# A change to a kernel

A Trainium2 kernel in raw Bass. Each change is traced through the code before it is run; then its result is given, and at the end why.

## The inputs

From the reference program:

~~~python
kernel_name = 'mk_seq_postln_d2_jaxref_r8_6c1e16'
~~~

The reference program's inputs, by name, type and shape:

~~~text
L0_attn_x: float32 [4, 512, 512]
L0_attn_A_log: float32 [512, 16]
L0_attn_D: float32 [512]
L0_attn_x_proj_w: float32 [48, 512]
L0_attn_dt_proj_w: float32 [512, 16]
L0_attn_dt_proj_b: float32 [512]
L0_ffn_router_w: float32 [512, 16]
L0_ffn_router_b: float32 [16]
L0_ffn_router_bias: float32 [16]
L0_ffn_ew1: float32 [16, 512, 128]
L0_ffn_eb1: float32 [16, 128]
L0_ffn_ew2: float32 [16, 512, 128]
L0_ffn_eb2: float32 [16, 128]
L0_ffn_ew3: float32 [16, 128, 512]
L0_ffn_eb3: float32 [16, 512]
L0_ffn_sw1: float32 [512, 256]
L0_ffn_sb1: float32 [256]
L0_ffn_sw2: float32 [512, 256]
L0_ffn_sb2: float32 [256]
L0_ffn_sw3: float32 [256, 512]
L0_ffn_sb3: float32 [512]
L1_attn_w_q: float32 [512, 512]
L1_attn_w_k: float32 [512, 512]
L1_attn_w_v: float32 [512, 512]
L1_attn_w_o: float32 [512, 512]
L1_ffn_w1: float32 [1792, 512]
L1_ffn_w1_scale: float32 [14, 4]
L1_ffn_w3: float32 [1792, 512]
L1_ffn_w3_scale: float32 [14, 4]
L1_ffn_w2: float32 [512, 1792]
L1_ffn_w2_scale: float32 [4, 14]
~~~

## The kernel

This version passes the check below. Parts that the changes do not touch are left out, as marked.

~~~python
from contextlib import ExitStack
import numpy as np
# ... lines 3 to 8 stand in the diff
AX = mybir.AxisListType
P = 128
BATCH, SEQ, DIM = 4, 512, 512
TOK = BATCH * SEQ
KC = DIM // P
TILES = TOK // P
NB = 512
BLOCKS = TOK // NB
PER_BLOCK = NB // P
STATE, RANK = 16, 16
EXPERTS, GROUPS, INTER = 16, 4, 128
MLPS = EXPERTS + 2
TOP = 2
SORTED = TOP * TILES + EXPERTS - 1
WUP = 2 * KC * INTER
WN = WUP + DIM
HEADS, DK = 32, 16
# ... lines 26 to 36 left out
        self.eng, self.sem, self.base, self.n = eng, sem, 0, 0
# ... lines 38 to 43 left out
        self.start, self.per = self.base + self.n, per
# ... lines 45 to 48 left out
def clear(nc, sems):
    numbers = sorted(s.num for s in sems)
    with nc.Block() as block:
        @block.gpsimd
        def _(pool):
            first = numbers[0]
            for n, after in zip(numbers, numbers[1:] + [None]):
                if after != n + 1:
                    pool.sem_clear(range(first, n + 1))
                    first = after
def scoped(nc, ctx, tag, reused=False, side=None):
# ... lines 60 to 62 left out
    def sb(name, shape, dt=F32):
        return ctx.enter_context(nc.sbuf_tensor(f"{tag}_{name}", shape, dt, side=side))
    def ps(name, shape):
        return ctx.enter_context(nc.psum_tensor(f"{tag}_{name}", shape, F32))
    def sem(name):
        sems.append(ctx.enter_context(nc.semaphore(f"{tag}_{name}")))
        return sems[-1]
# ... lines 70 to 75 left out
        sb, _, sem = scoped(nc, ctx, tag)
        self.raw = sb("raw", [P, KC * DIM])
# ... lines 78 to 91 left out
def ssm(nc, a, g):
    with ExitStack() as ctx:
        sb, ps, sem = scoped(nc, ctx, "ssm", reused=True)
        GAP = 32
        ROWS = 2 * GAP + STATE
        AT_B, AT_C = slice(GAP, GAP + STATE), slice(2 * GAP, 2 * GAP + STATE)
        AT_LO, BOTH = slice(3 * GAP, 3 * GAP + STATE), slice(2 * GAP, 4 * GAP)
        RING = 4
        STEPS = BATCH * STATE
        LAST = KC - 1
# ... lines 102 to 111 left out
        zero = sb("zero", [P, DIM])
# ... lines 113 to 118 left out
        pos = g.X[:, 2 * KC:4 * KC, :].rearrange("p (s c) t -> p s c t", s=2)
# ... lines 120 to 125 left out
        da = ps("da", [P, 2, NB])
        cbc = ps("cbc", [P, NB])
        aux = ps("aux", [P, NB])
# ... lines 129 to 135 stand in the diff
        pos0_ready, rest0_ready, low0_ready, part0_ready = sem("pos0_ready"), sem("rest0_ready"), sem("low0_ready"), sem("part0_ready")
        dt0_ready, u0_ready = sem("dt0_ready"), sem("u0_ready")
        dbx00_ready = sem("dbx00_ready")
        b_in, c_in = [sem(f"b_in{k}") for k in range(RING)], [sem(f"c_in{k}") for k in range(RING)]
        dbx0_ready, dbx_ready, h_ready, hc_ready, hp_ready = sem("dbx0_ready"), sem("dbx_ready"), sem("h_ready"), sem("hc_ready"), sem("hp_ready")
        y_own, y_pool, y_read = sem("y_own"), sem("y_pool"), sem("y_read")
        da_ready, c_ready, skip_ready = sem("da_ready"), sem("c_ready"), sem("skip_ready")
        block = ctx.enter_context(nc.Block())
# ... lines 144 to 148 left out
        def _(sp):
            sp.dma_start(g.XT[:, :, 0:NB], a["xT"].rearrange("(c p) t -> p c t", p=P)[:, :, 0:NB]).then_inc(x_in[0], 16)
# ... lines 151 to 161 left out
            def store_rows(b):
                sp.wait_ge(rows_copied, b + 1)
                sp.dma_start(g.brow_dram[:, b, :], rows[AT_B, b % 2, :]).then_inc(stored[b % 2], 16)
                sp.dma_start(g.crow_dram[:, b, :], rows[AT_C, b % 2, :]).then_inc(stored[b % 2], 16)
            store_rows(0)
            for n in range(STEPS):
                b, m = n // STATE, n % STATE
                if m == 0:
                    sp.wait_ge(stored[b % 2], 32 * (b // 2 + 1))
# ... lines 171 to 176 left out
                    sp.wait_ge(hp_ready, n - RING + 1)
                sp.dma_start(cbs[:, n % RING, :], g.crow_dram[m, b].partition_broadcast(P)).then_inc(c_in[n % RING], 16)
                if n == 1:
# ... lines 180 to 190 stand in the diff
            nc.gpsimd.memset(zero[:], 0.0).then_inc(zeroed, 1)
            nc.gpsimd.memset(sel[:].bitcast(F32), 0.0).then_inc(consts, 1)
            nc.gpsimd.memset(c_parts[:].bitcast(F32), 0.0).then_inc(consts, 1)
            nc.gpsimd.memset(g.ident[:], 0.0).then_inc(consts, 1)
            pool.wait_ge(consts, 3)
            nc.gpsimd.affine_select(out=g.ident[:], in_=g.ident[:], compare_op=ALU.not_equal, fill=1.0, base=0,
                                    pattern=[[-1, P]], channel_multiplier=1).then_inc(consts, 1)
            pool.wait_ge(consts, 4)
            nc.gpsimd.affine_select(out=sel[AT_C], in_=sel[AT_C].bitcast(F32), compare_op=ALU.not_equal, fill=1.0, base=0,
                                    pattern=[[-1, STATE], [0, P]], channel_multiplier=1).then_inc(consts, 1)
            pool.wait_ge(consts, 5)
            nc.gpsimd.affine_select(out=sel[AT_LO], in_=sel[AT_LO].bitcast(F32), compare_op=ALU.not_equal, fill=1.0, base=0,
                                    pattern=[[-1, STATE], [0, P]], channel_multiplier=1).then_inc(consts, 1)
            pool.wait_ge(consts, 6)
            def scaled_x(b, c):
                pool.wait_ge(dt_ready, made(b, c))
                pool.wait_ge(x_in[b], 16)
# ... lines 208 to 245 left out
        def _(act):
# ... lines 247 to 282 left out
            def positive(b, c):
# ... lines 284 to 288 left out
                nc.scalar.activation(pos[:, b % 2, c, :], z_of(b, c), ACT.Relu,
                                     bias=dtb[:, c:c + 1]).then_inc(pos_ready if b else pos0_ready, 1)
# ... lines 291 to 340 left out
            for i in range(STEPS * KC):
# ... lines 342 to 351 left out
                nc.scalar.activation(da[:, i % 2, :], dt[:, b % 2, c, :], ACT.Exp,
                                     scale=minus_a[:, c, n % STATE:n % STATE + 1]).then_inc(da_ready, 1)
# ... lines 354 to 383 left out
        def _(dve):
# ... lines 385 to 420 left out
            def weigh(n, c):
                k = by_dve(n) + c
                dve.wait_ge(h_ready, KC * n + c + 1)
                dve.wait_ge(c_ready, n + 1)
                if k >= 2:
                    dve.wait_ge(y_own, k - 1)
                nc.vector.tensor_tensor(hc[:, k % 2, :], cbc[:], h[:, n % 2, c, :], ALU.mult).then_inc(hc_ready, 1)
# ... lines 428 to 470 left out
        def _(pe):
# ... lines 472 to 519 left out
            def gather(n, c):
                b, m = n // STATE, n % STATE
                if m == 0:
                    if b:
                        pe.wait_ge(y_read, KC * (b - 1) + c + 1)
                    else:
                        pe.wait_ge(mag_ready, KC + c + 1)
                        pe.wait_ge(pos_ready, made(1, c))
                if c == LAST:
                    pe.wait_ge(hp_ready, n + 1)
                    pe.matmul(y[:, c, :], g.ident[:], hp[:, n % 2, :], start=(m == 0),
                              stop=(m == STATE - 1)).then_inc(y_pool, 1)
                else:
                    k = by_dve(n) + c
                    pe.wait_ge(hc_ready, k + 1)
                    pe.matmul(y[:, c, :], g.ident[:], hc[:, k % 2, :], start=(m == 0),
                              stop=(m == STATE - 1)).then_inc(y_own, 1)
# ... lines 537 to 570 left out
def normalise_and_score(nc, a, g):
    with ExitStack() as ctx:
        sb, ps, sem = scoped(nc, ctx, "ln1", reused=True)
        RING, LAG = 4, 2
# ... lines 575 to 587 left out
        turned, x_ready, x_turned, hi_ready, lo_ready = (sem("turned"), sem("x_ready"), sem("x_turned"), sem("hi_ready"),
# ... lines 589 to 595 left out
        block = ctx.enter_context(nc.Block())
        @block.sync
        def _(sp):
            sp.dma_start(router[:], a["router_w"].rearrange("(c p) e -> p c e", p=P)).then_inc(router_in, 16)
            for dst, name in ((g.router_b, "router_b"), (g.router_bias, "router_bias"), (g.order, "order")):
                sp.dma_start(dst[:], a[name].partition_broadcast(P)).then_inc(g.router_in, 16)
            for s in range(2):
                sp.dma_start(g.raw[s][:], a["w123"][EXPERTS + s]).then_inc(g.shared_in[s], 16)
# ... lines 604 to 609 stand in the diff
        @block.gpsimd
        def _(pool):
            pool.memset(b3[:], 0.0).then_inc(b3_zero, 1)
# ... lines 613 to 615 left out
            pool.tensor_tensor(both[:, :, EXPERTS:PAIR], router[:], both[:, :, 0:EXPERTS].bitcast(F32),
                               ALU.subtract).then_inc(router_lo, 1)
            pool.memset(g.gate[:, EXPERTS:MLPS, :], 1.0).then_inc(gate_set, 1)
            pool.memset(g.gate[:, MLPS:PAIR, :], 0.0).then_inc(gate_set, 1)
            for s in range(2):
                pool.wait_ge(g.shared_in[s], 16)
                pool.tensor_scalar(g.wh[s][:], g.raw[s][:, 0:WN], 1.0, 0.0, ALU.mult, ALU.add).then_inc(g.shared_hi, 1)
                pool.wait_ge(g.shared_hi, s + 1)
                pool.tensor_tensor(g.wl[s][:], g.raw[s][:, 0:WN], g.wh[s][:].bitcast(F32),
                                   ALU.subtract).then_inc(g.shared_lo, 1)
# ... lines 626 to 723 left out
        def _(act):
            def high_part(m):
                act.wait_ge(x_turned, m + 1)
                nc.scalar.activation(g.XH[:, :, m * P:(m + 1) * P], pt[m % 2][:], ACT.Copy).then_inc(hi_ready, 1)
            def deviation(t):
                act.wait_ge(var_ready, t + 1)
                nc.scalar.activation(std[:, t:t + 1], mv[:, t, 1:2], ACT.Sqrt, bias=eps[:, 0:1]).then_inc(std_ready, 1)
            def copy_scores(b):
# ... lines 732 to 734 left out
                src = plT if b < BLOCKS - 1 else pr[0]
                nc.scalar.activation(lgT[b % 2][:], src[0:PAIR, :], ACT.Copy).then_inc(copied_T, 1)
            act.wait_ge(eps_ready, 1)
            nc.scalar.activation(unused[:], eps[:], ACT.Sqrt)
            for t in range(TILES + LAG):
                if t >= LAG:
                    high_part(t - LAG)
                if t < TILES:
                    deviation(t)
                if t >= 2 * PER_BLOCK and t % PER_BLOCK == 1:
# ... lines 745 to 761 stand in the diff
        rb = g.router_b
        rbias, order = g.router_bias, g.order
        taken = 0
        def spare(shape):
            nonlocal taken
            n = int(np.prod(shape[1:]))
            flat = g.sums[0:shape[0], taken:taken + n]
            taken += n
            names = [f"a{k}" for k in range(len(shape) - 1)]
            return flat.rearrange(f"p ({' '.join(names)}) -> p {' '.join(names)}", **dict(zip(names, shape[1:])))
# ... lines 772 to 775 left out
        gm, gm2, geq, gkey, g1, g2, keep, low = (spare(grouped) for _ in
                                                 ("gm", "gm2", "geq", "gkey", "g1", "g2", "keep", "low"))
        one, two, three_ = (sb(n, [P, TILES]) for n in ("one", "two", "three"))
        gT = sb("gT", [3 * PAIR, TOK], F32R)
        upper, ones = sb("upper", [P, P]), sb("ones", [P, P])
        steps, before, tile_no = spare([P, TILES]), spare([P, EXPERTS, EXPERTS]), spare([P, SORTED])
        held, start, end = (sb(n, [P, EXPERTS]) for n in ("held", "start", "end"))
        by_expert = [P, EXPERTS, TILES]
        inner, until, at_row = spare(by_expert), spare(by_expert), spare(by_expert)
        over, early = spare([P, EXPERTS, TILES]), spare([P, EXPERTS, EXPERTS])
# ... lines 786 to 791 stand in the diff
        hl = sb("hl", [P, 2, NB], F32R)
# ... lines 793 to 808 stand in the diff
        def _(sp):
            sp.dma_start(inner[:], a["inner"].partition_broadcast(P)).then_inc(loaded, 16)
# ... lines 811 to 822 stand in the diff
            nc.gpsimd.memset(ones[:], 1.0).then_inc(consts, 1)
# ... lines 824 to 845 stand in the diff
                                   g.XL[:, c, cols], c == 0, c == KC - 1)
                    mm.then_inc(ready, 1)
            def down(q):
                e = q // BLOCKS
                pe.wait_ge(hl_ready, q + 1)
                for j in range(PER_BLOCK):
# ... lines 852 to 857 stand in the diff
                        t = PER_BLOCK * q + j
                        pe.matmul(py[j][:], gT[:, t * P:(t + 1) * P], g.b3[:], start=True, stop=False)
                    three(pe, py[j][:], hh[:, q % 2, cols], hl[:, q % 2, cols], g.wh[e][:, WUP:], g.wl[e][:, WUP:],
                          e == 1, True).then_inc(y_ready, 1)
            def turn_gates(b):
                for j in range(PER_BLOCK):
                    t = b * PER_BLOCK + j
# ... lines 865 to 877 stand in the diff
            pe.wait_ge(placed, 1)
            turn_gates(2)
# ... lines 880 to 891 left out
        def _(act):
            def weigh(q):
                act.wait_ge(g_ready, q + 1)
                if q >= 2:
                    act.wait_ge(h_ready, q - 1)
                nc.scalar.activation(silu[:, q % 2, :], pg[q % 2][:], ACT.Silu,
                                     bias=g.raw[q // BLOCKS][:, WN:WN + 1]).then_inc(s_ready, 1)
            def high_part(q):
                act.wait_ge(h_ready, q + 1)
                if q >= 2:
                    act.wait_ge(y_ready, PER_BLOCK * (q - 1))
                nc.scalar.activation(hh[:, q % 2, :], h[:, q % 2, :], ACT.Copy).then_inc(hh_ready, 1)
            def gates(n, b):
                act.wait_ge(turned, n + 1)
# ... lines 906 to 916 stand in the diff
            weigh(3)
            gates(3, 2)
            for q in range(2, STEPS):
# ... lines 920 to 925 stand in the diff
            def hidden(q):
                dve.wait_ge(u_ready, q + 1)
# ... lines 928 to 930 left out
                nc.vector.scalar_tensor_tensor(out=h[:, q % 2, :], in0=pu[q % 2][:], scalar=g.raw[q // BLOCKS][:, WN + 1:WN + 2],
                                               in1=silu[:, q % 2, :], op0=ALU.add, op1=ALU.mult).then_inc(h_ready, 1)
            def low_part(q):
                dve.wait_ge(hh_ready, q + 1)
                nc.vector.tensor_tensor(hl[:, q % 2, :], h[:, q % 2, :], hh[:, q % 2, :].bitcast(F32),
                                        ALU.subtract).then_inc(hl_ready, 1)
            def gate_low(n, b):
                cols = slice(b * NB, (b + 1) * NB)
                dve.wait_ge(gate_hi, 2 * (n + 1))
                nc.vector.tensor_tensor(gT[2 * PAIR:3 * PAIR, cols], py[b][0:PAIR, :], gT[0:PAIR, cols].bitcast(F32),
                                        ALU.subtract).then_inc(gate_ready, 1)
            def along(x, n):
                return x.unsqueeze(2).to_broadcast([P, TILES, n])
            def do(ins):
                own.step(ins)
                own.settle()
# ... lines 947 to 998 left out
            do(nc.vector.tensor_reduce(held[:], over[:], AX.X, ALU.add))
            do(nc.vector.tensor_tensor(early[:], before[:], held[:].unsqueeze(1).to_broadcast([P, EXPERTS, EXPERTS]),
                                       ALU.mult))
            do(nc.vector.tensor_reduce(start[:], early[:], AX.X, ALU.add))
            do(nc.vector.tensor_tensor(end[:], start[:], held[:], ALU.add))
            do(nc.vector.tensor_scalar(start[:], start[:], float(P), None, ALU.mult))
            do(nc.vector.tensor_tensor(place[:], at_row[:].rearrange("p e t -> p t e"), start[:].unsqueeze(1).to_broadcast(full), ALU.add))
            for k, e in enumerate((e1, e2)):
                do(nc.vector.tensor_tensor(chosen[:], e[:], place[:], ALU.mult))
# ... lines 1008 to 1013 stand in the diff
                    dve.wait_ge(y_ready, PER_BLOCK * q + j + 1)
                    if q >= BLOCKS:
                        dve.wait_ge(y_added, PER_BLOCK * (q - BLOCKS) + j + 1)
                    base = g.X if q < BLOCKS else g.Y
                    nc.vector.tensor_tensor(g.Y[:, t, :], py[j][:], base[:, t, :], ALU.add).then_inc(y_added, 1)
# ... lines 1019 to 1022 left out
            do(nc.vector.tensor_tensor(past[:], end[0:1].unsqueeze(1).to_broadcast([1, SORTED, EXPERTS]),
                                       tile_no[0:1].unsqueeze(2).to_broadcast([1, SORTED, EXPERTS]), ALU.is_le))
            do(nc.vector.tensor_reduce(owner[:], past[:], AX.X, ALU.add))
            nc.vector.tensor_scalar(g.owner[:], owner[:], EXPERTS - 1.0, None, ALU.min).then_inc(owned, 1)
# ... lines 1027 to 1032 stand in the diff
            add(STEPS - 1)
def sorted_experts(nc, a, g):
    with ExitStack() as ctx:
        sb, ps, sem = scoped(nc, ctx, "exp", reused=True)
        YS = 4
        GU = 2 * INTER
        g.late_raw = sb("raw", [P, WN + 2])[:]
        raw = raw_slots(g)
        x = g.early_x + [sb(f"x{k}", [P, DIM]) for k in range(EARLY_X, XS)]
# ... lines 1042 to 1049 left out
        py = [ps(f"py{k}", [P, DIM]) for k in range(2)]
        x_in, w_in = g.x_in, g.w_in
        y_stored = [sem(f"y_stored{k}") for k in range(YS)]
        x_turned, xh_ready, xl_ready = sem("x_turned"), sem("xh_ready"), sem("xl_ready")
        up_hi, up_lo = sem("up_hi"), sem("up_lo")
        gu_ready, gu_copied, gu_turned = sem("gu_ready"), sem("gu_copied"), sem("gu_turned")
        s_ready, h_ready = sem("s_ready"), sem("h_ready")
        y_ready, y_copied = sem("y_ready"), sem("y_copied")
        block = ctx.enter_context(nc.Block())
        def arrived(eng, sems, j):
            eng.wait_ge(sems[j % len(sems)], 16 * (j // len(sems) + 1))
        def steps(stages):
            for n in range(SORTED + max(lag for lag, _ in stages)):
                for lag, do in stages:
                    if 0 <= n - lag < SORTED:
                        do(n - lag)
        @block.sync
        def _(sp):
            def load_w(j):
                if j >= RAWS:
# ... lines 1070 to 1091 stand in the diff
        def _(pool):
            def up_weights_hi(j):
                arrived(pool, w_in, j)
                if j >= 2:
# ... lines 1096 to 1102 stand in the diff
                arrived(pe, x_in, j)
                if j >= 2:
                    pe.wait_ge(xl_ready, j - 1)
                for c in range(KC):
                    mm = pe.transpose(pt[j % 2][:, c, :], x[j % XS][:, c * P:(c + 1) * P], g.ident[:])
                mm.then_inc(x_turned, 1)
# ... lines 1109 to 1134 left out
        def _(act):
# ... lines 1136 to 1140 left out
            def gate(j):
# ... lines 1142 to 1144 left out
                nc.scalar.activation(silu[j % 2][:], pr[j % 2][:, 0:INTER], ACT.Silu,
                                     bias=raw[j % RAWS][:, WN:WN + 1]).then_inc(s_ready, 1)
# ... lines 1147 to 1174 left out
SET = 4
PAIRS = SET // 2
ROWS = P // 2
QTILES = NB // P
TERMS = 3 * DK
def load_terms(queue, g, slot, w, which, done):
    unit, half = w // 2, w % 2
    for r, part in enumerate(((0, 0, 1), (0, 1, 0))[which]):
        src = g.qk_dram[which, part, unit, half * SET * DK:(half + 1) * SET * DK, :]
        for k in range(2):
            at = k * ROWS + r * DK
            queue.dma_start(slot[at:at + DK, :, :].bitcast(F32),
                            src.rearrange("(h k d) t -> k d h t", k=2, d=DK)[k]).then_inc(done, 16)
def load_select(queue, g, slot, done):
    for k in range(2):
        at = k * ROWS + TERMS
# ... lines 1191 to 1193 left out
def load_row_maxima(queue, g, slot, w, done):
    src = g.max_dram[w % 2].rearrange("(t r) q -> r t q", r=2 * SET)
    for k in range(2):
        at = k * ROWS + TERMS
# ... lines 1198 to 1200 left out
class FirstSets:
    LOADED = 3
    STEPS = 2 * QTILES
    def __init__(self, nc, ctx):
        sb, _, sem = scoped(nc, ctx, "early", side="right")
# ... lines 1206 to 1215 left out
        self.stored, self.v_stored = ([sem(f"{n}{k}") for k in range(2)] for n in ("stored", "v_stored"))
def normalise_and_project(nc, a, g):
    with ExitStack() as ctx:
        sb, ps, sem = scoped(nc, ctx, "proj")
        f = g.first
        LAG, GRING = 2, len(g.gathered)
# ... lines 1222 to 1225 left out
        std = sb("std", [P, TILES])
        rstd = sb("rstd", [P, TILES])
        eps = sb("eps", [P, 1])
# ... lines 1229 to 1235 stand in the diff
            low = sb(f"wl{k}", [P, KC, DIM], F32R)
            wl.append([low[:, c, :] for c in range(KC)])
        hi, lo = f.hi, f.lo
# ... lines 1239 to 1241 left out
        p_first = [ps(f"first{k}", [P, NB]) for k in range(2)]
# ... lines 1243 to 1245 left out
        w_hi, v_lo, w_lo, pads, product = sem("w_hi"), sem("v_lo"), sem("w_lo"), sem("pads"), sem("product")
        added, stats_ready, var_ready, std_ready = sem("added"), sem("stats_ready"), sem("var_ready"), sem("std_ready")
        eps_ready, rstd_ready, x_ready, x_turned = sem("eps_ready"), sem("rstd_ready"), sem("x_ready"), sem("x_turned")
        xh_ready, xl_ready = sem("xh_ready"), sem("xl_ready")
        hi_ready, lo_ready, v_ready = sem("hi_ready"), sem("lo_ready"), sem("v_ready")
        stored, v_stored = f.stored, f.v_stored
# ... lines 1252 to 1259 left out
        order = [("tile", t) for t in range(FIRST)]
# ... lines 1261 to 1306 left out
        block = ctx.enter_context(nc.Block())
# ... lines 1308 to 1351 left out
        def _(pool):
            def gather(t):
                if t >= GRING:
                    pool.wait_ge(added, TOP * (t - GRING + 1))
                for k in range(TOP):
                    nc.gpsimd.indirect_dma_start(rows[t % GRING][:, k, :], None, g.sorted_y,
                                                 bass.IndirectOffsetOnAxis(g.at[:, k, t:t + 1], 0)
                                                 ).then_inc(g.gathered[t % GRING], 16)
# ... lines 1360 to 1369 left out
        def _(pe):
# ... lines 1371 to 1380 left out
            def unit(u):
                kind, b, i = units[u]
# ... lines 1383 to 1406 left out
            def first(p):
# ... lines 1408 to 1413 left out
                for k in range(2):
                    at = slice(k * ROWS, k * ROWS + TERMS)
# ... lines 1416 to 1426 left out
        def _(act):
# ... lines 1428 to 1439 left out
            def unit(u):
                kind = units[u][0]
# ... lines 1442 to 1478 left out
        def _(dve):
            nc.vector.memset(eps[:], EPS).then_inc(eps_ready, 1)
            def v_weights_lo(c):
                dve.wait_ge(w_hi, c + 1)
                nc.vector.tensor_tensor(wl[V][c], raw[V][:, c, :], wh[V][:, c, :].bitcast(F32),
                                        ALU.subtract).then_inc(v_lo, 1)
            def weights_lo(k, c):
                dve.wait_ge(w_hi, KC * k + c + 1)
                nc.vector.tensor_tensor(wl[k][c], raw[k][:, c, :], wh[k][:, c, :].bitcast(F32),
                                        ALU.subtract).then_inc(w_lo, 1)
            def add_row(t, k):
                if k == 0:
                    dve.wait_ge(g.gathered[t % GRING], 16 * TOP * (t // GRING + 1))
                else:
                    dve.wait_ge(added, TOP * t + k)
# ... lines 1494 to 1496 left out
            def inverse_std(m):
                dve.wait_ge(std_ready, m + 1)
# ... lines 1499 to 1508 stand in the diff
                dve.wait_ge(added, TOP * (t + 1))
                nc.vector.bn_stats(stats[:, t, :], g.Y[:, t, :]).then_inc(stats_ready, 1)
            def low_part(m):
                dve.wait_ge(xh_ready, m + 1)
                cols = slice(m * P, (m + 1) * P)
                nc.vector.tensor_tensor(g.XL[:, :, cols], pt[m % 2][:], g.XH[:, :, cols].bitcast(F32),
                                        ALU.subtract).then_inc(xl_ready, 1)
# ... lines 1516 to 1563 left out
def attend(nc, a, g):
    with ExitStack() as ctx:
        sb, ps, sem = scoped(nc, ctx, "att")
        f = g.first
        SETS = BATCH * HEADS // SET
        RING = 5
# ... lines 1570 to 1572 left out
        USED = TERMS + 2 * SET
# ... lines 1574 to 1595 left out
        block = ctx.enter_context(nc.Block())
# ... lines 1597 to 1677 left out
        def _(pe):
# ... lines 1679 to 1688 left out
            def first(step, item):
# ... lines 1690 to 1697 left out
                at = slice(k * ROWS, k * ROWS + TERMS)
# ... lines 1699 to 1705 left out
            def second(step, pair):
# ... lines 1707 to 1715 left out
                for k in range(2):
                    at = slice(k * ROWS, k * ROWS + USED)
# ... lines 1718 to 1721 left out
            def weigh(step):
                s, kt = step // STEPS, step % STEPS
                if kt == 0:
                    pe.wait_ge(v_in[s % RING], 16 * (s // RING + 1))
                    if s:
                        pe.wait_ge(o_copied, s)
                pe.wait_ge(exp_done, 2 * step + 2)
                for j in range(SET):
                    mm = pe.matmul(p_out[VPAD * j:VPAD * (j + 1), :], v[s % RING][:, kt, VPAD * j:VPAD * (j + 1)],
                                   prob[step % 2][:, j, :], start=(kt == 0), stop=(kt == STEPS - 1))
                mm.then_inc(pv_done, 1)
# ... lines 1733 to 1764 left out
        def _(act):
            def exps(step, pair):
# ... lines 1767 to 1770 left out
                nc.scalar.activation(prob[step % 2][:, js, :], p_second[second_place(step, pair) % 2][:], ACT.Exp,
                                     scale=DK ** -0.5).then_inc(exp_done, 1)
# ... lines 1773 to 1795 left out
        def _(dve):
# ... lines 1797 to 1814 left out
            def divide(s):
# ... lines 1816 to 1825 left out
                tile, at = s // per * PER_BLOCK, s % per * SET * DK
# ... lines 1827 to 1841 left out
class PairWeights:
    PAIR = 2 * P
    W13 = KC * 2 * PAIR
    WN = W13 + 2 * DIM
    PIECE = 512
# ... lines 1847 to 1849 left out
        sb, _, sem = scoped(nc, ctx, "pairs")
        self.a = a
        self.scales = sb("scales", [P, FPAIRS, self.WN // P])
        self.raw = sb("raw", [P, self.WN])
# ... lines 1854 to 1875 left out
        at = slice(k * self.PIECE, (k + 1) * self.PIECE)
# ... lines 1877 to 1885 left out
        per = self.PIECE // P
# ... lines 1887 to 1901 left out
def output_and_mlp(nc, a, g, out):
    with ExitStack() as ctx:
        sb, ps, sem = scoped(nc, ctx, "ffn")
# ... lines 1905 to 1908 left out
        LAST = STEPS - TILES
        EARLY = 8
# ... lines 1911 to 1914 left out
        scale = sb("scale", [P, 2])
# ... lines 1916 to 1925 left out
        pg, py = banks[0:2], banks[4:6]
        pt = [b[:, 0:2 * P].rearrange("p (i k) -> p i k", k=P) for b in banks[2:4]]
        g_ready, s_ready, h_ready = sem("g_ready"), sem("s_ready"), sem("h_ready")
        amax_ready, scale_ready, inv_ready = sem("amax_ready"), sem("scale_ready"), sem("inv_ready")
        hq_ready, turned, hh_ready, hl_ready = sem("hq_ready"), sem("turned"), sem("hh_ready"), sem("hl_ready")
        y_ready, y_added = sem("y_ready"), sem("y_added")
        eps_ready, stats_ready, var_ready = sem("eps_ready"), sem("stats_ready"), sem("var_ready")
        std_ready, rstd_ready, x_ready, stored = sem("std_ready"), sem("rstd_ready"), sem("x_ready"), sem("stored")
# ... lines 1934 to 1942 left out
        RING = 4
# ... lines 1944 to 1948 left out
        o_inv_ready, xq_ready, x_turned = sem("o_inv_ready"), sem("o_xq_ready"), sem("o_x_turned")
        xh_ready, xl_ready, factor_ready = sem("o_xh_ready"), sem("o_xl_ready"), sem("o_factor_ready")
        block = ctx.enter_context(nc.Block())
# ... lines 1952 to 2116 left out
        def _(act):
# ... lines 2118 to 2137 left out
            def centre_late(t):
                act.wait_ge(moved_ready, 1)
                nc.scalar.activation(g.X[:, t, :], g.Y[:, t, :], ACT.Identity, bias=moved[:, t:t + 1],
                                     scale=rstd[:, t:t + 1]).then_inc(late_ready, 1)
# ... lines 2142 to 2148 left out
        def _(dve):
# ... lines 2150 to 2193 left out
            for n in range(STEPS + 2):
# ... lines 2195 to 2204 left out
                at = n - (LAST + EARLY + 3)
# ... lines 2206 to 2221 left out
def program(nc, a, out):
    g = Shared()
    g.brow_dram = nc.dram_tensor("brow_dram", [STATE, BATCH, NB], F32, kind="Internal").ap()
    g.crow_dram = nc.dram_tensor("crow_dram", [STATE, BATCH, NB], F32, kind="Internal").ap()
    g.qk_dram = nc.dram_tensor("qk_dram", [2, 2, UNITS, P, NB], F32, kind="Internal").ap()
# ... lines 2227 to 2242 stand in the diff
        g.Y = sums[:].rearrange("p (t d) -> p t d", t=TILES)
        g.X = sb("X", [P, TILES, DIM])
        ssm(nc, a, g)
        with ExitStack() as later:
            sb, _, _ = scoped(nc, later, "later")
            g.XH = sb("XH", [P, KC, TOK], F32R)
            g.XL = sb("XL", [P, KC, TOK], F32R)
# ... lines 2250 to 2316 left out
        "tile_no": np.arange(SORTED, dtype=np.float32),
# ... lines 2318 to 2336 left out
~~~

## The check

Each version is built for the chip and then run in the instruction-level simulator with its race detector on. The run must end, and the outputs must be finite and agree with the reference within bounds. A version can fail by a data race, a semaphore race, a deadlock, NaN or inf, wrong values, a read of memory that it has not written, or a refusal by the build. The simulator fills memory that was never written with NaN and refuses most reads of bytes that still belong to an earlier tile.

## Change 1, to the kernel above

~~~diff
--- before.py
+++ after.py
@@ -3,6 +3,7 @@
 import concourse.bass as bass
 from concourse import mybir
 F32 = mybir.dt.float32
+BF16 = mybir.dt.bfloat16
 F32R = mybir.dt.float32r
 ALU = mybir.AluOpType
 ACT = mybir.ActivationFunctionType
@@ -129,7 +130,7 @@
         y = ps("y", [P, KC, NB])
         gaps, consts, zeroed, loaded, x_in = sem("gaps"), sem("consts"), sem("zeroed"), sem("loaded"), [sem(f"x_in{b}") for b in range(BATCH)]
         rows_ready, rows_copied, c_hi_ready, c_lo_ready = sem("rows_ready"), sem("rows_copied"), sem("c_hi_ready"), sem("c_lo_ready")
-        stored, cleared, a_ready, d1_ready = [sem("stored0"), sem("stored1")], sem("cleared"), sem("a_ready"), sem("d1_ready")
+        stored, a_ready, d1_ready = [sem("stored0"), sem("stored1")], sem("a_ready"), sem("d1_ready")
         z_ready, mag_ready, pos_ready, e_ready = sem("z_ready"), sem("mag_ready"), sem("pos_ready"), sem("e_ready")
         one_ready, nrest_ready, ln_ready = sem("one_ready"), sem("nrest_ready"), sem("ln_ready")
         off_ready, ln_settled, dt_summed, dt_ready, u_ready = sem("off_ready"), sem("ln_settled"), sem("dt_summed"), sem("dt_ready"), sem("u_ready")
@@ -180,11 +181,6 @@
                     store_rows(1)
                 if m == 9 and b + 2 < BATCH:
                     store_rows(b + 2)
-                if n == RING:
-                    sp.wait_ge(zeroed, 1)
-                if RING <= n < RING + SORTED:
-                    sp.dma_start(g.sorted_x.rearrange("(t p) d -> p t d", p=P)[:, n - RING, :], zero[:]).then_inc(cleared, 16)
-            sp.wait_ge(cleared, 16 * SORTED)
         @block.gpsimd
         def _(pool):
             nc.gpsimd.memset(wx[:], 0.0).then_inc(gaps, 1)
@@ -604,6 +600,9 @@
             sp.wait_ge(b3_zero, 1)
             for k in range(3):
                 sp.dma_start(b3[k * PAIR:k * PAIR + MLPS, :], a["b3"]).then_inc(b3_in, 16)
+            for m in range(TILES):
+                sp.wait_ge(x_ready, m + 1)
+                sp.dma_start(g.x_dram[m * P:(m + 1) * P, :], g.X[:, m, :]).then_inc(g.x_saved, 16)
             sp.wait_ge(select_set, 3)
             sp.dma_start(g.select_dram, select[:]).then_inc(g.selected, 16)
             sp.wait_ge(g.selected, 16)
@@ -745,17 +744,18 @@
                     copy_scores(t // PER_BLOCK - 2)
             copy_scores(BLOCKS - 1)
 RAWS, XS, EARLY_X = 8, 5, 3
-EARLY_W = (0, 1, 2, 3, 5, 7)
+EARLY_W = (0, 1, 2, 3, 6, 7)
 def raw_slots(g):
     def inside(k):
         return g.X[:].rearrange("p a b -> p (a b)")[:, k * (WN + 2):(k + 1) * (WN + 2)]
-    return [inside(4), inside(0), inside(1), g.raw[0][:], g.raw[1][:], inside(2), g.late_raw, inside(3)]
+    return [inside(0), inside(1), inside(2), g.raw[0][:], g.raw[1][:], g.late_raw, inside(3), inside(4)]
 def load_expert(nc, sp, a, g, j):
     e = nc.values_load(g.owner[0:1, j:j + 1], engines=(mybir.EngineType.SP,), min_val=0, max_val=EXPERTS - 1)
     sp.dma_start(raw_slots(g)[j % RAWS].unsqueeze(1), a["w123"][bass.ds(e, 1)].rearrange("e p w -> p e w")
                  ).then_inc(g.w_in[j % RAWS], 16)
-def load_sorted(sp, g, x, j):
-    sp.dma_start(x[:], g.sorted_x.rearrange("(t p) d -> p t d", p=P)[:, j, :]).then_inc(g.x_in[j % XS], 16)
+def gather_tile(pool, g, x, j):
+    pool.indirect_dma_start(x[:], None, g.x_dram, bass.IndirectOffsetOnAxis(g.token[:, j:j + 1], 0)
+                            ).then_inc(g.x_in[j % XS], 16)
 def route_and_share(nc, a, g):
     with ExitStack() as ctx:
         sb, ps, sem = scoped(nc, ctx, "route", reused=True)
@@ -786,6 +786,15 @@
         past, owner = spare([1, SORTED, EXPERTS]), spare([1, SORTED])
         place, chosen = spare(full), spare(full)
         at = spare([P, TOP, TILES])
+        counts = spare([P, P + 1])
+        lane, number = counts[:, 0:P], counts[:, P:P + 1]
+        row, tile = (sb(n, [P, TOP * TILES]) for n in ("row", "tile"))
+        low_bits = sb("low_bits", [P, TOP * TILES], mybir.dt.int32)
+        PART = TOP * TILES // 4
+        by_row = [x[:].bitcast(BF16).rearrange("p (n r) -> p n r", r=P) for x in g.early_x]
+        by_row.append(spare([P, PART * P // 2]).bitcast(BF16).rearrange("p (n r) -> p n r", r=P))
+        by_tile = sb("by_tile", [P, 2, TOP * TILES, SORTED], BF16)
+        token = sb("tok", [P, SORTED])
         silu = sb("silu", [P, 2, NB])
         h = sb("h", [P, 2, NB])
         hh = sb("hh", [P, 2, NB], F32R)
@@ -793,16 +802,18 @@
         pg = [ps(f"pg{k}", [P, NB]) for k in range(2)]
         pu = [ps(f"pu{k}", [P, NB]) for k in range(2)]
         py = [ps(f"py{k}", [P, DIM]) for k in range(PER_BLOCK - 1)] + [g.pl]
+        found = py[3][:, 0:2 * SORTED].rearrange("p (k j) -> p k j", k=2)
         pl = g.pl[:].rearrange("p (t e) -> p t e", e=PAIR)
         rank, total = (py[2][:, k * EXPERTS * TILES:(k + 1) * EXPERTS * TILES].rearrange("p (e t) -> p e t", t=TILES)
                        for k in range(2))
         loaded, consts, exped = sem("loaded"), sem("consts"), sem("exped")
         picked, ranked, gated, placed = sem("picked"), sem("ranked"), sem("gated"), sem("placed")
         turned, gate_hi, gate_ready, dve_chain = sem("turned"), sem("gate_hi"), sem("gate_ready"), sem("dve_chain")
-        scattered = g.scattered
+        parted, rows_apart, rows_abs, rows_set = sem("parted"), sem("rows_apart"), sem("rows_abs"), sem("rows_set")
+        tiles_set, counted, listed = sem("tiles_set"), sem("counted"), sem("listed")
         g_ready, u_ready, s_ready, hh_ready = sem("g_ready"), sem("u_ready"), sem("s_ready"), sem("hh_ready")
         h_ready, hl_ready, y_ready, y_added = sem("h_ready"), sem("hl_ready"), sem("y_ready"), sem("y_added")
-        owned = sem("owned")
+        owned, lane_ready, lane_copied = sem("owned"), sem("lane_ready"), sem("lane_copied")
         STEPS = 2 * BLOCKS
         block = ctx.enter_context(nc.Block())
         @block.sync
@@ -811,12 +822,13 @@
             sp.dma_start(steps[:], a["steps"].partition_broadcast(P)).then_inc(loaded, 16)
             sp.dma_start(before[:], a["before"].partition_broadcast(P)).then_inc(loaded, 16)
             sp.dma_start(tile_no[:], a["tile_no"].partition_broadcast(P)).then_inc(loaded, 16)
-            sp.wait_ge(scattered, 16 * TOP * TILES)
-            for j in range(EARLY_X):
-                load_sorted(sp, g, g.early_x[j], j)
+            sp.wait_ge(g.x_saved, 16 * TILES)
             sp.wait_ge(owned, 1)
-            sp.wait_ge(y_added, PER_BLOCK * BLOCKS)
-            for j in EARLY_W:
+            for j, block in zip(EARLY_W, (0, 1, 2, None, 3, 3)):
+                if block is None:
+                    sp.wait_ge(h_ready, BLOCKS)
+                else:
+                    sp.wait_ge(y_added, PER_BLOCK * (block + 1))
                 load_expert(nc, sp, a, g, j)
         @block.gpsimd
         def _(pool):
@@ -824,22 +836,34 @@
             pool.wait_ge(consts, 1)
             nc.gpsimd.affine_select(out=upper[:], in_=ones[:], compare_op=ALU.is_gt, fill=0.0, base=0,
                                     pattern=[[1, P]], channel_multiplier=-1).then_inc(consts, 1)
-            pool.wait_ge(placed, 1)
-            for t in range(TILES):
-                if t and t % PER_BLOCK == 0:
-                    pool.wait_ge(scattered, 16 * TOP * t)
-                for k in range(TOP):
-                    nc.gpsimd.indirect_dma_start(g.sorted_x, bass.IndirectOffsetOnAxis(g.at[:, k, t:t + 1], 0),
-                                                 g.X[:, t, :], None).then_inc(scattered, 16)
-            pool.wait_ge(scattered, 16 * TOP * TILES)
+            pool.wait_ge(lane_copied, 1)
+            pool.wait_ge(parted, 2)
+            for k in range(4):
+                n = slice(k * PART, (k + 1) * PART)
+                pool.tensor_tensor(by_row[k], lane.unsqueeze(1).to_broadcast([P, PART, P]),
+                                   row[:, n].unsqueeze(2).to_broadcast([P, PART, P]), ALU.subtract).then_inc(rows_apart, 1)
+            pool.wait_ge(listed, 1)
+            pool.wait_ge(g.x_saved, 16 * TILES)
+            for j in range(EARLY_X):
+                gather_tile(pool, g, g.early_x[j], j)
         @block.tensor
         def _(pe):
+            def find_tokens():
+                pe.wait_ge(rows_set, 4)
+                pe.wait_ge(tiles_set, 2)
+                pe.wait_ge(y_added, 2 * PER_BLOCK)
+                for n in range(TOP * TILES):
+                    mm = pe.matmul(found, by_row[n // PART][:, n % PART, :], by_tile[:, :, n, :], start=(n == 0),
+                                   stop=(n == TOP * TILES - 1))
+                mm.then_inc(counted, 1)
             def up(q):
                 e, tb = q // BLOCKS, q % BLOCKS
                 cols = slice(tb * NB, (tb + 1) * NB)
                 if q >= 2:
                     pe.wait_ge(h_ready, q - 1)
                 for out, at, ready in ((pg, 0, g_ready), (pu, KC * INTER, u_ready)):
+                    if q == 5 and out is pu:
+                        find_tokens()
                     for c in range(KC):
                         w = slice(at + c * INTER, at + (c + 1) * INTER)
                         mm = three(pe, out[q % 2][:], g.wh[e][:, w], g.wl[e][:, w], g.XH[:, c, cols],
@@ -852,6 +876,8 @@
                     cols = slice(j * P, (j + 1) * P)
                     if q:
                         pe.wait_ge(y_added, PER_BLOCK * (q - 1) + j + 1)
+                    if q == 2 and j == 3:
+                        pe.wait_ge(listed, 1)
                     if q == 0:
                         pe.wait_ge(gate_ready, (1, 2, BLOCKS, BLOCKS)[j])
                     if e == 0:
@@ -865,13 +891,16 @@
                     mm = pe.transpose(py[b][0:PAIR, j * P:(j + 1) * P], g.gate[:, :, t], g.ident[:])
                 mm.then_inc(turned, 1)
             up(0)
+            pe.wait_ge(consts, 2)
+            pe.matmul(py[0][:, 0:P], ones[:], upper[:], start=True, stop=True)
+            pe.matmul(py[0][:, P:P + 1], upper[:], ones[:, 0:1], start=True, stop=True).then_inc(lane_ready, 1)
             up(1)
             up(2)
-            pe.wait_ge(consts, 2)
             pe.wait_ge(picked, 1)
             pe.matmul(rank, upper[:], esum[:].rearrange("p t e -> p e t"), start=True, stop=True)
             pe.matmul(total, ones[:], esum[:].rearrange("p t e -> p e t"), start=True, stop=True).then_inc(ranked, 1)
             pe.wait_ge(gated, 1)
+            pe.wait_ge(lane_copied, 1)
             for b in (0, 1, 3):
                 turn_gates(b)
             up(3)
@@ -906,11 +935,19 @@
                 for k in range(2):
                     nc.scalar.activation(gT[k * PAIR:(k + 1) * PAIR, b * NB:(b + 1) * NB], py[b][0:PAIR, :],
                                          ACT.Copy).then_inc(gate_hi, 1)
+            def equal_rows(k):
+                act.wait_ge(rows_apart, k + 1)
+                nc.scalar.activation(by_row[k], by_row[k], ACT.Abs).then_inc(rows_abs, 1)
+                act.wait_ge(rows_abs, k + 1)
+                nc.scalar.activation(by_row[k], by_row[k], ACT.Relu, bias=1.0, scale=-1.0).then_inc(rows_set, 1)
             act.wait_ge(dve_chain, 4)
             nc.scalar.activation(ex[:], lg2[:], ACT.Exp).then_inc(exped, 1)
-            for q in (0, 1):
-                weigh(q)
-                high_part(q)
+            weigh(0)
+            act.wait_ge(lane_ready, 1)
+            nc.scalar.activation(counts, py[0][:, 0:P + 1], ACT.Copy).then_inc(lane_copied, 1)
+            high_part(0)
+            weigh(1)
+            high_part(1)
             weigh(2)
             for n, b in enumerate((0, 1, 3)):
                 gates(n, b)
@@ -920,6 +957,9 @@
                 if q >= BLOCKS:
                     weigh(q)
                 high_part(q)
+                if q in (2, 3):
+                    equal_rows(2 * q - 4)
+                    equal_rows(2 * q - 3)
         @block.vector
         def _(dve):
             own = Chain(dve, dve_chain)
@@ -1008,6 +1048,29 @@
                 do(nc.vector.tensor_reduce(at[:, k, :], chosen[:], AX.X, ALU.add))
             own.settle()
             nc.vector.tensor_copy(g.at[:], at[:]).then_inc(placed, 1)
+            flat = at.rearrange("p k t -> p (k t)")
+            dve.wait_ge(placed, 1)
+            do(nc.vector.tensor_scalar(low_bits[:], g.at[:].rearrange("p k t -> p (k t)"), P - 1, None, ALU.bitwise_and))
+            nc.vector.tensor_copy(row[:], low_bits[:]).then_inc(parted, 1)
+            dve.wait_ge(parted, 1)
+            nc.vector.tensor_tensor(tile[:], flat, row[:], ALU.subtract).then_inc(parted, 1)
+            def tiles_of():
+                first, second = by_tile[:, 0], by_tile[:, 1]
+                steps_ = tile_no[:].unsqueeze(1).to_broadcast([P, TOP * TILES, SORTED])
+                dve.wait_ge(parted, 2)
+                do(nc.vector.tensor_scalar(tile[:], tile[:], 1.0 / P, None, ALU.mult))
+                do(nc.vector.tensor_tensor(first, steps_, tile[:].unsqueeze(2).to_broadcast([P, TOP * TILES, SORTED]),
+                                           ALU.is_equal))
+                for k in range(TOP):
+                    n = slice(k * TILES, (k + 1) * TILES)
+                    do(nc.vector.tensor_tensor(second[:, n], first[:, n],
+                                               tile_no[:, 0:TILES].unsqueeze(2).to_broadcast([P, TILES, SORTED]), ALU.mult))
+                nc.vector.tensor_scalar(first, first, number, None, ALU.mult).then_inc(tiles_set, 2)
+            def list_tokens():
+                dve.wait_ge(counted, 1)
+                do(nc.vector.tensor_scalar(token[:], found[:, 1], float(P), None, ALU.mult))
+                do(nc.vector.tensor_tensor(token[:], token[:], found[:, 0], ALU.add))
+                nc.vector.tensor_copy(g.token[:], token[:]).then_inc(listed, 1)
             def add(q):
                 for j in range(PER_BLOCK):
                     t = PER_BLOCK * (q % BLOCKS) + j
@@ -1027,6 +1090,11 @@
             for q in range(2, STEPS):
                 if q > 2:
                     hidden(q)
+                if q == 3:
+                    dve.wait_ge(lane_copied, 1)
+                    tiles_of()
+                if q == 4:
+                    list_tokens()
                 add(q - 2)
                 low_part(q)
             add(STEPS - 2)
@@ -1070,22 +1138,17 @@
                     sp.wait_ge(y_ready, j - RAWS + 1)
                 if j not in EARLY_W:
                     load_expert(nc, sp, a, g, j)
-            def load_x(j):
-                if j >= XS:
-                    sp.wait_ge(x_turned, j - XS + 1)
-                if j >= EARLY_X:
-                    load_sorted(sp, g, x[j % XS], j)
             def load_next(last):
                 sp.wait_ge(y_ready, last + 1)
-                sp.dma_start(g.X[:, 3 * KC:4 * KC, :], a["wqkvT"][2].rearrange("(c p) e -> p c e", p=P)
+                sp.dma_start(g.X[:, 0:KC, :], a["wqkvT"][2].rearrange("(c p) e -> p c e", p=P)
                              ).then_inc(g.v_landed, 16)
             def store_y(j):
-                if j == SORTED - 7:
+                if j == SORTED - 6:
                     load_next(j)
                 sp.wait_ge(y_copied, j + 1)
                 sp.dma_start(g.sorted_y.rearrange("(t p) d -> p t d", p=P)[:, j, :], y[j % YS][:]
                              ).then_inc(y_stored[j % YS], 16)
-            steps([(0, load_x), (0, load_w), (RAWS, store_y)])
+            steps([(0, load_w), (RAWS, store_y)])
             for k in range(YS):
                 sp.wait_ge(y_stored[k], 16 * len(range(k, SORTED, YS)))
         @block.gpsimd
@@ -1096,7 +1159,16 @@
                     pool.wait_ge(gu_ready, j - 1)
                 nc.gpsimd.tensor_scalar(g.wh[j % 2][:, 0:WUP], raw[j % RAWS][:, 0:WUP], 1.0, 0.0, ALU.mult,
                                         ALU.add).then_inc(up_hi, 1)
-            steps([(0, up_weights_hi)])
+            def gather(j):
+                if j >= XS:
+                    pool.wait_ge(x_turned, j - XS + 1)
+                if j >= EARLY_X:
+                    gather_tile(pool, g, x[j % XS], j)
+            gather(EARLY_X)
+            for n in range(SORTED):
+                if EARLY_X + 1 + n < SORTED:
+                    gather(EARLY_X + 1 + n)
+                up_weights_hi(n)
         @block.tensor
         def _(pe):
             def turn(j):
@@ -1229,7 +1301,7 @@
         unused = sb("unused", [P, 1])
         rows = [t[:].bitcast(F32) for k in range(2) for t in (f.qs[k], f.ks[k])]
         minus = f.minus
-        raw = [g.X[:, KC * k:KC * (k + 1), :] for k in (3, 1, 2)]
+        raw = [g.X[:, KC * k:KC * (k + 1), :] for k in range(3)]
         wh = [sb(f"wh{k}", [P, KC, DIM], F32R) for k in range(3)]
         wl = [[t[:, k % PAIRS, :] for t in (f.qs[2], f.ks[2]) for k in range(PAIRS)]]
         for k in (Q, K):
@@ -1499,10 +1571,10 @@
                 nc.vector.reciprocal(rstd[:, m:m + 1], std[:, m:m + 1]).then_inc(rstd_ready, 1)
             def centre(m):
                 dve.wait_ge(rstd_ready, m + 1)
-                if KC <= m < 3 * KC:
+                if m < KC:
+                    dve.wait_ge(v_lo, KC)
+                elif m < 3 * KC:
                     dve.wait_ge(w_lo, KC * (m // KC))
-                elif m >= 3 * KC:
-                    dve.wait_ge(v_lo, KC)
                 nc.vector.tensor_scalar(g.X[:, m, :], g.Y[:, m, :], mv[:, m, 0:1], rstd[:, m:m + 1], ALU.subtract,
                                         ALU.mult).then_inc(x_ready, 1)
             def stats_of(t):
@@ -2227,16 +2299,17 @@
     g.v_dram = nc.dram_tensor("v_dram", [TILES, P, HEADS * VPAD], F32, kind="Internal").ap()
     g.max_dram = nc.dram_tensor("max_dram", [2, QTILES * 2 * SET, P], F32, kind="Internal").ap()
     g.select_dram = nc.dram_tensor("select_dram", [2 * SET, 2, PAIRS, NB], F32, kind="Internal").ap()
-    g.sorted_x = nc.dram_tensor("sorted_x", [SORTED * P, DIM], F32, kind="Internal").ap()
+    g.x_dram = nc.dram_tensor("x_dram", [TOK, DIM], F32, kind="Internal").ap()
     g.sorted_y = nc.dram_tensor("sorted_y", [SORTED * P, DIM], F32, kind="Internal").ap()
     with ExitStack() as ctx:
         sb, _, sem = scoped(nc, ctx, "all")
-        g.scattered, g.gathered = sem("scattered"), [sem(f"gathered{k}") for k in range(4)]
+        g.x_saved, g.gathered = sem("x_saved"), [sem(f"gathered{k}") for k in range(4)]
         g.v_landed, g.selected = sem("v_landed"), sem("selected")
         g.ident = sb("ident", [P, P])
         g.gate = sb("gate", [P, PAIR, TILES])
         g.weight, g.at = sb("weight", [P, TOP, TILES]), sb("at", [P, TOP, TILES], mybir.dt.int32)
         g.owner = sb("owner", [1, SORTED], mybir.dt.int32)
+        g.token = sb("token", [P, SORTED], mybir.dt.int32)
         sums = sb("sums", [P, KC * TOK])
         g.sums = sums
         g.XT = sums[:].rearrange("p (c t) -> p c t", c=KC)
~~~

### Trace

1. Hunks in order.
- `BF16` added.
- ssm: `cleared`, the 47 zero DMAs and their wait leave SP.
- ln1 SP: stores `g.X[:, m, :]` to `g.x_dram`, incrementing `g.x_saved`.
- `EARLY_W` changed, `raw_slots` reordered; `load_sorted` becomes `gather_tile`.
- route: `counts` and `by_row[3]` in `g.sums`; `row`, `tile`, `low_bits`, `by_tile`, `token` in SBUF; `found` in `py[3]`; new work on Pool, PE, ACT, DVE.
- exp: x loads move to Pool; `load_next` targets X tiles 0 to 3 at j = 41.
- proj: V weights move to slice 0; `centre` waits change.
- program: `x_dram`, `x_saved`, `g.token`.

2. Removed ssm block. It zeroed `sorted_x`, whose padding rows had no writer. `sorted_x` is gone and `x_dram` has exactly TOK rows, all written by 16 stores. `zero` is still memset, harmlessly.

3. x_dram. Does the gather see every row? Each store waits `x_ready >= m + 1`; Pool waits `g.x_saved` at 16*16 = 256, the full sum of all 16 DMAs, before gathering. The full-count wait closes it. SP takes the same wait before loading experts over X.

4. Lane constants. `upper[p,i]` is 1 for i > p. `ones.T @ upper` gives i in every partition; `upper.T @ ones` gives p. They take `py[0]` columns 0..127 and 128. The second start clears bits only, columns are disjoint and neither accumulates further. ACT copies after `lane_ready`; PE waits `lane_copied` before `turn_gates` reuses `py[0]`. On ACT only `weigh(0)` precedes it, which needs `up(0)`, so no cycle.

5. Arithmetic. `low_bits` = at & 127 on int32, with a raw immediate. `tile` = (at - row)/128, exact. `by_row` = relu(1 - |lane - row|); differences within ±127 are exact in bf16. `first` is one where the slot's tile equals j; `second` is `first` times t (0..15); then `first` is scaled by p (up to 127). All exact in bf16. The flat n is k*16+t, and the slice per k matches. The PE sum over 32 n gives p and t per slot; token = 128*t + p. An empty slot gives token 0, in range and finite; its y row is not pointed to by `g.at`.

6. Shapes: an `early_x` row is 512 fp32 = 1024 bf16 = 8*128, and PART = 8. The spare one has 512 fp32 too. `found` is [P,2,47], as is `by_tile[:, :, n, :]`. 94 fp32 fit the bank.

7. Do the adds into `g.Y` overwrite spare data? Y block q occupies sums columns 2048q..2048q+2047. Let X0 be the spare total before `steps`. `tile_no` starts at X0+16+256 = X0+272. After it: 768, 512, 752, 47, 512, 32 put `counts` at X0+2942 and `by_row[3]` at X0+3071..X0+3583. `tiles_of` runs at q = 3 after `add(0)` and before `add(1)`, so `tile_no` needs X0 >= 1776. The group arrays (64 per array if [P,TILES,GROUPS]) give 512, and five full-size arrays of 256 would reach 1792. The declarations are left out; names such as `lg2`, `ex`, `e1`, `e2`, `esum` make that plausible. With that X0, `counts` and `by_row[3]` lie above 4096, touched only by `add(2)` or later. `add(2)` follows `list_tokens`, which waits `counted`; that follows every read of `by_row`, and those follow Pool's reads of `lane`.

8. `found` bank. PE waits `y_added >= 8`, so `add(1)` has read `py[3]`. `down(2)` at j = 3 waits `listed`. DVE reads happen between. Is there a cycle? DVE at q = 3 does `hidden(3)`, `tiles_of`, `add(1)`; at q = 4 it does `hidden(4)`, then waits `counted`. PE reaches the pu half of `up(5)` after `h_ready >= 4`, and needs `down(1)` issued earlier. The issue loop is left out; a sequence down(0), up(4), down(1), up(5) satisfies all. ACT supplies `rows_set` 4 after `high_part(3)`, needing `y_ready` 8 from `down(1)`; fine in that order.

9. Same-engine pairs: ACT waits `rows_abs` before Relu. DVE's `do` settles; `parted` is waited before `row` is read. The last op gives `tiles_set` 2, after `second` has settled. Relu takes immediate bias 1.0; the Trainium skill states immediates exist.

10. Slots. WN+2 = 1538. inside(0) is columns 0..1537, tiles 0..3: block 0. inside(1) ends at 3075, tile 6: block 1. inside(2) ends at 4613, tile 9: block 2. inside(3) and (4) reach tile 15: block 3. Raw slot 3 is `g.raw[0]`, whose bias users for q = 0..3 end at `h_ready` 4. All match the zip. `block` there is local to the SP function.

11. `load_next` writes columns 0..2047, slots 0 and 1; their last experts are j = 40 and 41. It waits `y_ready >= 42`. Closed.

12. Pool in exp: gather(3), then gather(n+4) before up(n). gather(5) waits `x_turned` 1, from turn(0), whose x was gathered in route. Weights lag by no more than one item, so no cycle. The early gathers overwrite `by_row[0..2]` after `listed`, after PE finished.

13. proj: V now in tiles 0..3, Q in 4..7, K in 8..11. `centre(m<4)` waits `v_lo` 4. DVE must have issued the four `v_weights_lo` before; the loop is left out. V was loaded in the previous phase, so its being handled first is plausible.

14. Space in route, bytes per partition: XH, XL, X, sums 131072; raw 12304; wh, wl 24576; early_x 6144; ident, gate (PAIR taken as 32), b3, weight, at, owner, token about 5250; gT 8192; silu, h, hh, hl 16384; upper, ones 1024; by_tile 6016; row, tile, low_bits 384; tok 188. That is about 211530 against about 212,800. Small left-out tiles join it, so the sum is close and cannot be completed.

15. Weighing: nothing printed fails. The riskiest new access is `by_row[3]` inside `g.sums`, closed by `dve.wait_ge(counted, 1)` before `add(2)`. Remaining doubts are SBUF space, the place of `tile_no`, and the hidden loops. The forecast is a pass.

Verdict before the run: it passes the check (chance of passing: 77 in 100).

### Result

The version passed the check. It also gave the right result on a Trainium2 chip.

## Why change 1 passed

A near version failed with a data race:

~~~text
RaceCondition: Single-core race (core 0)
WRITE(all_X) without proper synchronization with prior op WRITE(all_X) that updates mlps_w_in6 to 96, but this WRITE only waited on mlps_w_in6 >= 80. Both are SDMA packets (numbered per (queue, engine) ring, over the whole run, in the order their producers registered them): prior is packets on HWDGE queue of SP (qSPDynamicHW) engines 0,1,2,3,4,5,6,7,8,9,10,11,12,13,14,15 (#261 on engine 0); current is packets on HWDGE queue of SP (qSPDynamicHW) engines 0,1,2,3,4,5,6,7,8,9,10,11,12,13,14,15 (#263 on engine 0): same ring (engine 0), but no packet from #261 up to (not including) #263 carries DMB  [cut]
[cut]
~~~

From that version to this one:

~~~diff
--- before.py
+++ after.py
@@ -1141,8 +1141,8 @@
             def load_next(last):
                 sp.wait_ge(y_ready, last + 1)
-                sp.dma_start(g.X[:, 3 * KC:4 * KC, :], a["wqkvT"][2].rearrange("(c p) e -> p c e", p=P)
+                sp.dma_start(g.X[:, 0:KC, :], a["wqkvT"][2].rearrange("(c p) e -> p c e", p=P)
                              ).then_inc(g.v_landed, 16)
             def store_y(j):
-                if j == SORTED - 8:
+                if j == SORTED - 6:
                     load_next(j)
                 sp.wait_ge(y_copied, j + 1)
@@ -1302,5 +1302,5 @@
         rows = [t[:].bitcast(F32) for k in range(2) for t in (f.qs[k], f.ks[k])]
         minus = f.minus
-        raw = [g.X[:, KC * k:KC * (k + 1), :] for k in (3, 1, 2)]
+        raw = [g.X[:, KC * k:KC * (k + 1), :] for k in range(3)]
         wh = [sb(f"wh{k}", [P, KC, DIM], F32R) for k in range(3)]
         wl = [[t[:, k % PAIRS, :] for t in (f.qs[2], f.ks[2]) for k in range(PAIRS)]]
@@ -1572,8 +1572,8 @@
             def centre(m):
                 dve.wait_ge(rstd_ready, m + 1)
-                if KC <= m < 3 * KC:
+                if m < KC:
+                    dve.wait_ge(v_lo, KC)
+                elif m < 3 * KC:
                     dve.wait_ge(w_lo, KC * (m // KC))
-                elif m >= 3 * KC:
-                    dve.wait_ge(v_lo, KC)
                 nc.vector.tensor_scalar(g.X[:, m, :], g.Y[:, m, :], mv[:, m, 0:1], rstd[:, m:m + 1], ALU.subtract,
                                         ALU.mult).then_inc(x_ready, 1)
~~~

The riskiest place is `load_next`, which writes V weights into `g.X` while late expert weights still use it. The deciding rule is a skill page's: a DMA's write is not ordered after an earlier DMA's write on the same queue, so the first one must be known complete before the second is issued, for example by a wait on its semaphore or through its consumer.

In the near version, `store_y(39)` loaded columns 6144 to 8191 of X. Slot 6 is `inside(3)`, columns 4614 to 6151, and shares 6144 to 6151 with them. Slot 6 serves j = 6, 14, 22, 30, 38 and 46. SP issues `load_w(46)` in trip 46 and `load_next(39)` in trip 47, after only `y_ready` 40. That proves use of the fifth load, `mlps_w_in6` 80; the sixth brings 96 and may still be landing. This matches the message's two writes of `all_X` and both values.

This version writes `g.X[:, 0:KC, :]`, columns 0 to 2047, which meets only slots 0 and 1 (columns 0 to 3075). Their last experts are j = 40 and 41; the next would be 48 and 49, past 46. `if j == SORTED - 6:` calls `load_next(41)`, and `sp.wait_ge(y_ready, last + 1)` waits for 42, after both slots were loaded and used. Experts 42 to 46 use slots 2 to 6, of which those inside X begin at column 3076.

The trace in hindsight. The forecast was right. Step 11 closes the risk that broke the near version, with slots 0 and 1, experts 40 and 41, and `y_ready` 42. Step 4 is false in "On ACT only `weigh(0)` precedes it": `act.wait_ge(dve_chain, 4)` and the Exp into `ex` precede it too. Step 7 gives the end of `by_row[3]` as X0+3583, but its 512 columns from X0+3071 end at X0+3582, which changes nothing in the argument. Steps 7, 8, 13 and 14 rested on left-out lines: the spare total before `steps`, the PE issue loop, the DVE loop before `centre`, and the small tiles. The pass settles that the build found space, that these loops do not deadlock, and that `tile_no` survives until `tiles_of` reads it.

To carry over. When a prefetch target overlays ring slots, map its columns to every slot it touches, even by a few columns, and find each slot's last load by index modulo the ring. The wait before the prefetch must cover that last load and its use, since issue order on one DMA queue does not order the writes.
